# A change to a kernel

A Trainium2 kernel in Tile for eight cores. Each change is traced through the code before it is run; then its result is given, and at the end why.

## The inputs

From the reference program:

~~~python
kernel_name = 'mk_macaron_d1_jaxref_r8_f04208'
~~~

The reference program's inputs, by name, type and shape, before any split over the cores:

~~~text
L0_attn_x: bfloat16 [4, 512, 256]
L0_attn_wq_codes: bfloat16 [256, 2048]
L0_attn_wq_scales: bfloat16 [8, 2048]
L0_attn_bq: bfloat16 [2048]
L0_attn_wk_codes: bfloat16 [256, 2048]
L0_attn_wk_scales: bfloat16 [8, 2048]
L0_attn_bk: bfloat16 [2048]
L0_attn_wv_codes: bfloat16 [256, 2048]
L0_attn_wv_scales: bfloat16 [8, 2048]
L0_attn_bv: bfloat16 [2048]
L0_attn_wo_codes: bfloat16 [2048, 256]
L0_attn_wo_scales: bfloat16 [64, 256]
L0_attn_bo: bfloat16 [256]
L0_ffn_router_w: bfloat16 [64, 256]
L0_ffn_router_bias: bfloat16 [64]
L0_ffn_gate_w: bfloat16 [64, 64, 256]
L0_ffn_up_w: bfloat16 [64, 64, 256]
L0_ffn_down_w: bfloat16 [64, 256, 64]
L0_ffn_sh_gate_w: bfloat16 [2, 256, 256]
L0_ffn_sh_up_w: bfloat16 [2, 256, 256]
L0_ffn_sh_down_w: bfloat16 [2, 256, 256]
~~~

## The kernel

This version passes the check below. Parts that the changes do not touch are left out, as marked.

~~~python
from concourse import mybir, bass
from concourse.masks import make_identity
BF = mybir.dt.bfloat16
F16 = mybir.dt.float16
F32 = mybir.dt.float32
F32R = mybir.dt.float32r
AF = mybir.ActivationFunctionType
ALU = mybir.AluOpType
AX = mybir.AxisListType
GROUPS = [list(range(8))]
ALL = ("core_a", "core_b", "hbm")
SHIFT = 60.0
EPS = 1e-5
BIG = float(2 ** 20)
def input_shard_spec():
    s = {
        "L0_attn_x": (None, ALL, None),
        "L0_ffn_gate_w": (ALL, None, None),
        "L0_ffn_up_w": (ALL, None, None),
        "L0_ffn_down_w": (ALL, None, None),
    }
    for n in "qkv":
        s["L0_attn_w%s_codes" % n] = (None, ALL)
        s["L0_attn_w%s_scales" % n] = (None, ALL)
        s["L0_attn_b%s" % n] = (ALL,)
    return s
def bcast(ap, shape):
    return ap.to_broadcast(shape)
class Kernel:
    def __init__(self, tc, ins, outs, sb, ps):
        self.tc, self.nc, self.ins, self.out, self.sb, self.ps = tc, tc.nc, ins, outs[0], sb, ps
        self.n = 0
        self.todo = []
    def t(self, shape, dt, name):
        self.n += 1
        return self.sb.tile(shape, dt, name="%s_%d" % (name, self.n))
    def tf(self, shape, dt, name, tag=None):
        return self.sbf.tile(shape, dt, name=name, tag=tag or name)
    def bank(self, dt=F32):
        n = 512 if dt == F32 else 1024
        return self.ps.tile([128, n], dt, name="bank_%s" % ("a" if dt == F32 else "b"), tag="bank")
    def warm(self, n):
        p = self.bank()
        for _ in range(n):
            self.nc.tensor.matmul(p[:, :], self.idbf[:], self.wsrc[:], start=True, stop=True)
    def group(self, stream, dsts):
        assert not self.todo
        self.cm = self.tc.collective(replica_groups=GROUPS, shared_outs=dsts, sems=len(dsts), stream=stream)
        self.cc = self.cm.__enter__()
        self.todo = list(self.cc.sems)
    def exchange(self, dst, src, pattern, stream, kind="repeat"):
        if self.todo:
# ... lines 53 to 57 left out
            return
        with self.tc.collective(replica_groups=GROUPS, shared_outs=[dst], sems=1, stream=stream) as cc:
            (r,) = cc.sems
            inc = cc.remote_dma_broadcast_einops(dst, src, remote_sem=r, **{kind: pattern})
            cc.wait_inc(r, inc, acquire=[dst])
    def constants(self):
        nc = self.nc
        self.id32 = self.t([128, 128], F32, "id32")
        make_identity(nc, self.id32[:])
        self.wsrc = self.t([128, 512], BF, "wsrc")
        nc.vector.memset(self.wsrc[:], 0.0)
        self.mhalf = self.t([128, 2], F32, "mhalf")
        nc.vector.memset(self.mhalf[:], -0.5)
        self.negc = self.t([128, 1], F32, "negc")
        nc.vector.memset(self.negc[:], -SHIFT)
        self.ones = self.t([128, 128], BF, "ones")
        nc.vector.memset(self.ones[:], 1.0)
        C = self.t([128, 128], BF, "C")
        nc.vector.memset(C[:], 0.0)
        nc.vector.memset(C[0:64, 64:128], 1.0)
        blk = self.t([128, 128], BF, "blk")
        nc.vector.memset(blk[:], 0.0)
        nc.vector.memset(blk[0:64, 0:64], 1.0)
        nc.vector.memset(blk[64:128, 64:128], 1.0)
        self.dsel = self.t([128, 2, 8], F32, "dsel")
        nc.vector.memset(self.dsel[:], 0.0)
        for g in range(2):
            for q in range(4):
                nc.vector.memset(self.dsel[32 * q:32 * q + 32, g, 4 * g + q:4 * g + q + 1], 1.0)
        self.idbf = self.t([128, 128], BF, "idbf")
        nc.vector.tensor_copy(self.idbf[:], self.id32[:])
        self.id16 = self.t([128, 128], F16, "id16")
        nc.vector.tensor_copy(self.id16[:], self.id32[:])
        tri = self.t([128, 128], BF, "tri")
        nc.gpsimd.affine_select(out=tri[:], in_=blk[:], pattern=[[1, 128]], compare_op=ALU.is_gt, fill=0.0, base=0, channel_multiplier=-1)
        self.C, self.blk, self.tri = C, blk, tri
        self.iotc = self.t([128, 32, 4], BF, "iotc")
        nc.gpsimd.iota(self.iotc[:], pattern=[[1, 32], [0, 4]], base=0, channel_multiplier=0, allow_small_or_imprecise_dtypes=True)
        self.p32 = self.t([128, 1], F32, "p32")
        for q in range(4):
            nc.gpsimd.iota(self.p32[32 * q:32 * q + 32, :], pattern=[[0, 1]], base=0, channel_multiplier=1, allow_small_or_imprecise_dtypes=True)
    def constants2(self):
        self.perm = self.t([128, 4, 32], F32, "perm")
        self.np32 = self.t([128, 1], F32, "np32")
        self.nc.vector.tensor_scalar(out=self.np32[:], in0=self.p32[:], scalar1=-1.0, scalar2=None, op0=ALU.mult)
        self.nc.vector.tensor_copy(self.perm[:], self.id32[:].rearrange("p (c e) -> p e c", c=32))
    def constants3(self):
        self.sel = self.t([64, 64, 32], BF, "sel")
        self.nc.gpsimd.tensor_copy(self.sel[:], self.idbf[0:64, 0:64].unsqueeze(2).to_broadcast([64, 64, 32]))
    def load_first(self):
        nc, ins = self.nc, self.ins
        self.xb = self.t([128, 2, 256], BF, "xb")
        nc.sync.dma_start(out=self.xb[:], in_=ins["L0_attn_x"][:, :, :].rearrange("b i d -> (b i) d").rearrange("(j p) d -> p j d", p=128))
        self.rw = self.t([64, 256], BF, "rw")
        nc.sync.dma_start(out=self.rw[:], in_=ins["L0_ffn_router_w"][:, :])
        self.rbb = self.t([128, 64], BF, "rbb")
        nc.sync.dma_start(out=self.rbb[:], in_=ins["L0_ffn_router_bias"][:].unsqueeze(0).to_broadcast([128, 64]))
        self.sw = {}
        for k in ("gate", "up"):
            self.load_shared(k)
        self.sT = {}
    def load_shared(self, k):
        w = self.t([128, 4, 256], BF, "s" + k)
        self.nc.sync.dma_start(out=w[:], in_=self.ins["L0_ffn_sh_%s_w" % k][:, :, :].rearrange("s (c p) d -> p (s c) d", p=128))
        self.sw[k] = w
    def load_expert(self):
        nc, ins = self.nc, self.ins
        self.gw = self.tf([128, 4, 256], BF, "gw")
        self.uw = self.tf([128, 4, 256], BF, "uw")
        nc.vector.memset(self.gw[:, 0, 0:1], 0.0)
        for w, k in ((self.gw, "gate"), (self.uw, "up")):
            nc.sync.dma_start(out=w[:], in_=ins["L0_ffn_%s_w" % k][:, :, :].rearrange("(q e) f d -> (e f) q d", e=2))
        self.dw = self.tf([128, 2, 4, 2, 64], BF, "dw")
        for k in range(2):
            for g in range(2):
                nc.sync.dma_start(out=self.dw[:, k, :, g, :], in_=ins["L0_ffn_down_w"][4 * g:4 * g + 4, k * 128:(k + 1) * 128, :].rearrange("e p f -> p e f"))
        self.load_shared("down")
    def load_attn(self):
        nc, ins = self.nc, self.ins
        self.wc, self.ws, self.bias = {}, {}, {}
        for n in "qkv":
            c = self.t([128, 2, 256], BF, "wc" + n)
            nc.sync.dma_start(out=c[:], in_=ins["L0_attn_w%s_codes" % n][:, :].rearrange("(k p) f -> p k f", p=128))
            s = self.t([128, 2, 256], BF, "ws" + n)
            for k in range(2):
                nc.sync.dma_start(out=s[:, k, :], in_=ins["L0_attn_w%s_scales" % n][4 * k:4 * k + 4, :].unsqueeze(1).to_broadcast([4, 32, 256]))
            self.wc[n], self.ws[n] = c, s
            b = self.t([128, 2], BF, "b" + n)
            nc.sync.dma_start(out=b[:], in_=ins["L0_attn_b%s" % n][:].rearrange("(h p) -> p h", p=128), allow_slow_non_contiguous=True)
            self.bias[n] = b
        self.bvr = self.t([128, 256], BF, "bvr")
        nc.sync.dma_start(out=self.bvr[:], in_=ins["L0_attn_bv"][:].unsqueeze(0).to_broadcast([128, 256]))
        self.woc = self.tf([128, 16, 256], BF, "woc")
        nc.sync.dma_start(out=self.woc[:], in_=ins["L0_attn_wo_codes"][:, :].rearrange("(h p) d -> p h d", p=128))
        self.wos = self.tf([128, 16, 256], BF, "wos")
        for blk in range(4):
            nc.sync.dma_start(out=self.wos[32 * blk:32 * blk + 32], in_=ins["L0_attn_wo_scales"][:, :].rearrange("(h k) d -> k h d", k=4)[blk].unsqueeze(0).to_broadcast([32, 16, 256]))
        self.bob = self.t([128, 256], BF, "bob")
        nc.sync.dma_start(out=self.bob[:], in_=ins["L0_attn_bo"][:].unsqueeze(0).to_broadcast([128, 256]))
    def prep_router(self):
        nc = self.nc
        p = self.bank(BF)
        for k in range(2):
            nc.tensor.transpose(p[:, k * 64:k * 64 + 64], self.rw[:, k * 128:(k + 1) * 128], self.idbf[0:64, 0:64])
        self.rwTb = self.t([128, 2, 64], BF, "rwTb")
        nc.scalar.copy(self.rwTb[:], p[:, 0:128].rearrange("p (k e) -> p k e", k=2))
        self.rwT = self.t([128, 2, 64], F32, "rwT")
    def prep_router2(self):
        nc = self.nc
        p = self.bank()
        for k in range(2):
            nc.tensor.matmul(p[:, 0:64], self.ones[:], self.rwTb[:, k, :], start=(k == 0), stop=(k == 1))
        self.sumR = self.t([128, 64], F32, "sumR")
        nc.scalar.copy(self.sumR[:], p[:, 0:64])
        self.rb = self.t([128, 64], F32, "rb")
        nc.vector.tensor_copy(self.rb[:], self.rbb[:])
    def prep_gu(self, i):
        nc = self.nc
        if i == 0:
            self.gu = self.t([128, 2, 8, 128], BF, "gu")
        w = (self.gw, self.uw)[i]
        p = self.bank(BF)
        for q in range(4):
            for k in range(2):
                nc.tensor.transpose(p[:, (q * 2 + k) * 128:(q * 2 + k) * 128 + 128], w[:, q, k * 128:(k + 1) * 128], self.idbf[:])
        for k in range(2):
            nc.scalar.copy(
                self.gu[:, k, :, i * 64:i * 64 + 64].rearrange("p (q e) f -> p q e f", q=4),
                p[:, :].rearrange("p (q k e f) -> p q k e f", q=4, k=2, e=2)[:, :, k],
            )
    def prep_dT(self):
        nc = self.nc
        self.dT = self.t([128, 4, 256], BF, "dT")
        p = self.bank(BF)
        for e in range(4):
            for k in range(2):
                nc.tensor.transpose(p[:, (e * 2 + k) * 128:(e * 2 + k) * 128 + 128], self.dw[:, k, e].rearrange("p g f -> p (g f)"), self.idbf[:])
        nc.scalar.copy(self.dT[:].rearrange("p e d -> p (e d)"), p[:, :])
    def prep_sumW(self):
        nc = self.nc
        q0 = self.bank()
        for e in range(8):
            g, e4 = divmod(e, 4)
            for k in range(2):
                nc.tensor.matmul(q0[32 * e4:32 * e4 + 32, g * 128:g * 128 + 128], self.ones[:, 0:32], self.gu[:, k, e, :], start=(k == 0), stop=(k == 1), tile_position=(0, 32 * e4))
        self.sumW = self.t([128, 2, 128], F32, "sumW")
        nc.scalar.copy(self.sumW[:].rearrange("p g f -> p (g f)"), q0[:, 0:256])
    def prep_shared(self, key):
        nc = self.nc
        w = self.sw[key]
        o = self.t([128, 4, 256], BF, "sT" + key)
        p = self.bank(BF)
        for c in range(4):
            for k in range(2):
                nc.tensor.transpose(p[:, (c * 2 + k) * 128:(c * 2 + k) * 128 + 128], w[:, c, k * 128:(k + 1) * 128], self.idbf[:])
        if key == "down":
            for s in range(2):
                nc.scalar.copy(
                    o[:, s * 2:s * 2 + 2, :].rearrange("p k (c d) -> p k c d", c=2),
                    p[:, s * 512:(s + 1) * 512].rearrange("p (c k d) -> p k c d", c=2, k=2),
                )
        else:
            ov = o[:].rearrange("p c d -> p (c d)").rearrange("p (k c f) -> p k c f", k=2, c=4)
            nc.scalar.copy(ov, p[:, :].rearrange("p (c k f) -> p k c f", c=4, k=2))
        self.sT[key] = o
    def prep_attn(self):
        nc = self.nc
        self.W, self.WR = {}, {}
        for n in "qkv":
            w = self.t([128, 2, 256], F16, "W" + n)
            nc.vector.tensor_tensor(out=w[:], in0=self.wc[n][:], in1=self.ws[n][:], op=ALU.mult)
            self.W[n] = w
            r = self.tf([128, 2, 256], F32R, "WR" + n, tag={"q": "gw", "k": "uw", "v": "dw"}[n])
            nc.scalar.copy(r[:], w[:])
            self.WR[n] = r
        self.bf = {}
        for n in "qkv":
            b = self.t([128, 2], F32, "bf" + n)
            nc.vector.tensor_copy(b[:], self.bias[n][:])
            self.bf[n] = b
        self.bvb = self.t([128, 256], F32, "bvb")
        nc.vector.tensor_copy(self.bvb[:], self.bvr[:])
        self.bigr = self.t([128, 128], F32R, "bigr")
        nc.vector.tensor_scalar(out=self.bigr[:], in0=self.ones[:], scalar1=BIG, scalar2=None, op0=ALU.mult)
        self.tiny = self.t([128, 1], F32, "tiny")
        nc.vector.memset(self.tiny[:], 1e-33)
    def prep_wo(self):
        nc = self.nc
        self.Wo = self.t([128, 16, 256], F32R, "Wo")
        for h in range(16):
            nc.gpsimd.tensor_tensor(out=self.Wo[:, h], in0=self.woc[:, h], in1=self.wos[:, h], op=ALU.mult)
    def f_begin(self, x, first):
        self.fx, self.first = x, first
        t = self.tf
        self.f_st, self.f_mv = t([128, 2, 6], F32, "st"), t([128, 2, 2], F32, "mv")
        self.f_ve, self.f_rstd, self.f_negm = t([128, 2], F32, "ve"), t([128, 2], F32, "rstd"), t([128, 2], F32, "negm")
        self.f_xt = [t([128, 2, 128], BF if first else F32, "xt%d" % j) for j in range(2)]
        self.f_T, self.f_Lb, self.f_e = t([128, 2, 64], F32, "T"), t([128, 2, 64], F32, "Lb"), t([128, 2, 64], F32, "e")
        self.f_em, self.f_nm = t([128, 2, 64], F32, "em"), t([128, 2, 64], F32, "nm")
        self.f_m8, self.f_mx = t([128, 2, 8], F32, "m8"), t([128, 2], F32, "mx")
        self.f_nmx, self.f_ss, self.f_rs = t([128, 2], F32, "nmx"), t([128, 2], F32, "ss"), t([128, 2], F32, "rs")
        self.f_pay = [t([128, 8, 10], F32, "pay%d" % j) for j in range(2)]
        self.f_v = [t([128, 8, 10], F32, "v%d" % j) for j in range(2)]
        self.f_xall = [t([128, 8, 256], BF if first else F16, "xall%d" % j) for j in range(2)]
        self.f_x16 = t([128, 2, 256], F16, "x16")
        self.f_xT16 = t([128, 2, 256], F16, "xT16")
        self.f_hs = t([128, 4, 256], F16, "hs")
        self.f_mk = [t([128, 8, 8], BF, "mk%d" % j) for j in range(2)]
        self.f_tot = [t([128, 8], BF, "tot%d" % j) for j in range(2)]
        self.f_far = [t([128, 8, 8], F32, "far%d" % j) for j in range(2)]
        self.f_posm = [t([128, 8, 8], BF, "posm%d" % j) for j in range(2)]
        self.f_posb = [t([128, 8, 8], BF, "posb%d" % j) for j in range(2)]
        self.f_ex = [t([128, 2, 8, 10], F16, "ex%d" % j) for j in range(2)]
        self.f_oh = t([128, 16, 256], BF, "oh")
        self.f_posT = t([64, 256], BF, "posT")
        self.f_comb = t([128, 16, 256], F16, "comb")
        self.f_xo = self.t([128, 2, 256], F32, "xo") if first else t([128, 2, 256], BF, "xo2")
    def f_stats(self, j):
        nc, x = self.nc, self.fx
        nc.vector.bn_stats(out=self.f_st[:, j, :], in_=x[:, j, :])
        nc.vector.bn_aggr(out=self.f_mv[:, j, :], in_=self.f_st[:, j, :])
        nc.vector.tensor_scalar(out=self.f_ve[:, j:j + 1], in0=self.f_mv[:, j, 1:2], scalar1=EPS, scalar2=None, op0=ALU.add)
        nc.vector.tensor_scalar(out=self.f_negm[:, j:j + 1], in0=self.f_mv[:, j, 0:1], scalar1=-1.0, scalar2=None, op0=ALU.mult)
    def f_rstd_op(self, js):
        c = slice(js[0], js[-1] + 1)
        self.nc.gpsimd.tensor_tensor(out=self.f_rstd[:, c], in0=self.f_ve[:, c], in1=self.mhalf[:, c], op=ALU.pow)
    def f_send_x(self, j):
        src = self.fx[:, j, :] if self.first else self.f_x16[:, j, :]
        self.exchange(self.f_xall[j][:], src, "R p f -> S p R f", "x%d" % j)
    def f_norm16(self, j, eng=None):
        (eng or self.nc.vector).tensor_scalar(out=self.f_x16[:, j, :], in0=self.fx[:, j, :], scalar1=self.f_mv[:, j, 0:1], scalar2=self.f_rstd[:, j:j + 1], op0=ALU.subtract, op1=ALU.mult)
    def f_norm16s(self, j):
        nm = self.tf([128, 1], F32, "nmr")
        self.nc.gpsimd.tensor_tensor(out=nm[:], in0=self.f_negm[:, j:j + 1], in1=self.f_rstd[:, j:j + 1], op=ALU.mult)
        self.nc.scalar.activation(out=self.f_x16[:, j, :], in_=self.fx[:, j, :], func=AF.Identity, scale=self.f_rstd[:, j:j + 1], bias=nm[:, 0:1])
    def f_tr_x(self, j, p=None, copy=None):
        nc = self.nc
        p = p or self.bank(BF if self.first else F32)
        for k in range(2):
            nc.tensor.transpose(p[:, k * 128:(k + 1) * 128], self.fx[:, j, k * 128:(k + 1) * 128], (self.idbf if self.first else self.id32)[:])
        (copy or nc.scalar.copy)(self.f_xt[j][:].rearrange("p k n -> p (k n)"), p[:, 0:256])
    def f_router_mm(self, js):
        nc = self.nc
        self.f_pl = self.bank()
        rw = self.rwTb if self.first else self.rwT
        for j in js:
            for k in range(2):
                nc.tensor.matmul(self.f_pl[:, j * 64:j * 64 + 64], self.f_xt[j][:, k, :], rw[:, k, :], start=(k == 0), stop=(k == 1))
    def f_top(self, js):
        self.f_top_a(js)
        self.f_top_a2(js)
        self.f_top_e(js)
        self.f_top_b(js)
    def f_top_a(self, js, between=None):
        nc = self.nc
        c = slice(js[0], js[-1] + 1)
        T, Lb = self.f_T, self.f_Lb
        for j in js:
            nc.vector.scalar_tensor_tensor(out=T[:, j], in0=self.sumR[:], scalar=self.f_negm[:, j:j + 1], in1=self.f_pl[:, j * 64:j * 64 + 64], op0=ALU.mult, op1=ALU.add)
        nc.vector.tensor_reduce(out=self.f_mx[:, c], in_=T[:, c], axis=AX.X, op=ALU.max)
        if between:
            between()
        for j in js:
            nc.vector.scalar_tensor_tensor(out=Lb[:, j], in0=T[:, j], scalar=self.f_rstd[:, j:j + 1], in1=self.rb[:], op0=ALU.mult, op1=ALU.add)
        nc.vector.scalar_tensor_tensor(out=self.f_nmx[:, c], in0=self.f_mx[:, c], scalar=-1.0, in1=self.f_rstd[:, c], op0=ALU.mult, op1=ALU.mult)
    def f_top_a2(self, js):
        nc, Lb = self.nc, self.f_Lb
        for j in js:
            nc.vector.max(out=self.f_m8[:, j, :], in_=Lb[:, j, :])
        for j in js:
            nc.vector.tensor_scalar(out=self.f_nm[:, j], in0=Lb[:, j], scalar1=self.f_m8[:, j, 3:4], scalar2=-1.0, op0=ALU.is_ge, op1=ALU.add)
    def f_top_e(self, js):
        for j in js:
            self.nc.scalar.activation(out=self.f_e[:, j], in_=self.f_T[:, j], func=AF.Exp, scale=self.f_rstd[:, j:j + 1], bias=self.f_nmx[:, j:j + 1])
    def f_top_b(self, js):
        nc, Lb = self.nc, self.f_Lb
        c = slice(js[0], js[-1] + 1)
        for j in js:
            nc.vector.scalar_tensor_tensor(out=self.f_em[:, j], in0=Lb[:, j], scalar=self.f_m8[:, j, 3:4], in1=self.f_e[:, j], op0=ALU.is_ge, op1=ALU.mult, accum_out=self.f_ss[:, j:j + 1])
        nc.vector.reciprocal(self.f_rs[:, c], self.f_ss[:, c])
        for j in js:
            nc.vector.scalar_tensor_tensor(out=self.f_pay[j][:, :, 0:8], in0=self.f_em[:, j].rearrange("p (s e) -> p s e", s=8), scalar=self.f_rs[:, j:j + 1],
                                           in1=self.f_nm[:, j].rearrange("p (s e) -> p s e", s=8), op0=ALU.mult, op1=ALU.add)
    def f_pay_extra(self, j):
        nc = self.nc
        if self.first:
            nc.gpsimd.tensor_copy(self.f_pay[j][:, :, 8], self.f_rstd[:, j:j + 1].to_broadcast([128, 8]))
        nc.gpsimd.tensor_copy(self.f_pay[j][:, :, 9], self.f_negm[:, j:j + 1].to_broadcast([128, 8]))
    def f_send_r(self, j):
        self.exchange(self.f_v[j][:], self.f_pay[j][:], "R p S f -> S p R f", "r%d" % j, "rearrange")
    def f_tr_x16(self, js):
        self.f_tr_x16_mm(js)
        self.f_tr_x16_cp(js)
    def f_tr_x16_mm(self, js):
        self.f_pt = self.bank(F16)
        for j in js:
            for k in range(2):
                self.nc.tensor.transpose(self.f_pt[:, (j * 2 + k) * 128:(j * 2 + k + 1) * 128], self.f_x16[:, j, k * 128:(k + 1) * 128], self.id16[:])
    def f_tr_x16_cp(self, js, copy=None):
        for j in js:
            (copy or self.nc.vector.tensor_copy)(self.f_xT16[:, :, j * 128:(j + 1) * 128], self.f_pt[:, j * 256:(j + 1) * 256].rearrange("p (k n) -> p k n", k=2))
    def f_shared_up(self, c2, js):
        nc = self.nc
        n0, n1 = js[0] * 128, (js[-1] + 1) * 128
        n = n1 - n0
        wv = {k: self.sT[k][:].rearrange("p c d -> p (c d)").rearrange("p (k f) -> p k f", k=2) for k in ("gate", "up")}
        pgs, pus = self.bank(), self.bank()
        for pt, key in ((pgs, "gate"), (pus, "up")):
            for c in range(2):
                for k in range(2):
# ... lines 368 to 370 left out
    def s_shared_mm(self, j):
        wv = {k: self.sT[k][:].rearrange("p c d -> p (c d)").rearrange("p (k f) -> p k f", k=2) for k in ("gate", "up")}
        self.f_sh[j] = [self.bank(), self.bank()]
        for pt, key in zip(self.f_sh[j], ("gate", "up")):
            for c in range(4):
                for k in range(2):
                    self.nc.tensor.matmul(pt[:, c * 128:(c + 1) * 128], wv[key][:, k, c * 128:(c + 1) * 128], self.f_xT16[:, k, j * 128:(j + 1) * 128], start=(k == 0), stop=(k == 1))
    def s_shared_out(self, j, func):
        pg, pu = self.f_sh[j]
        self.f_sg[j], self.f_su[j] = self.tf([128, 512], F32, "ths%d" % j), self.sbr.tile([128, 512], F32, name="as%d" % j, tag="rl")
        self.nc.scalar.activation(out=self.f_sg[j][:], in_=pg[:, :], func=func)
        self.nc.scalar.activation(out=self.f_su[j][:], in_=pu[:, :], func=AF.Copy, scale=0.5)
    def s_shared_mul(self, j):
        v = [t[:].rearrange("p (c n) -> p c n", c=4) for t in (self.f_sg[j], self.f_su[j])]
        self.nc.gpsimd.tensor_tensor(out=self.f_hs[:, :, j * 128:(j + 1) * 128], in0=v[0], in1=v[1], op=ALU.mult)
# ... lines 386 to 401 left out
    def f_pos(self, j):
        self.f_pos_a(j)
        self.f_pos_mm(j)
        self.f_pos_b(j)
    def f_pos_a(self, j):
        nc = self.nc
        v, mk, tot, far = self.f_v[j], self.f_mk[j], self.f_tot[j], self.f_far[j]
        nc.vector.tensor_scalar(out=mk[:], in0=v[:, :, 0:8], scalar1=0.0, scalar2=None, op0=ALU.is_ge)
        with nc.allow_low_precision("counts of at most 8 are exact"):
            nc.vector.tensor_reduce(out=tot[:], in_=mk[:].rearrange("p r e -> p e r"), axis=AX.X, op=ALU.add)
        nc.vector.tensor_scalar(out=far[:], in0=v[:, :, 0:8], scalar1=0.0, scalar2=1000.0, op0=ALU.is_lt, op1=ALU.mult)
# ... lines 413 to 423 left out
    def f_pos_b(self, j):
        self.nc.vector.tensor_tensor(out=self.f_posm[j][:], in0=self.f_pp[:, 0:64].rearrange("p (r e) -> p r e", r=8), in1=self.f_far[j][:], op=ALU.add)
    def f_send_p(self, j):
        self.exchange(self.f_posb[j][:], self.f_posm[j][:], "R p S f -> S p R f", "p%d" % j, "rearrange")
    def f_ex_op(self, j, eng=None):
        eng, ex = eng or self.nc.vector, self.f_ex[j]
        eng.tensor_copy(ex[:, 0], self.f_v[j][:])
        eng.tensor_tensor(out=ex[:, 1], in0=self.f_v[j][:], in1=ex[:, 0], op=ALU.subtract)
    def f_onehot(self, j, i):
        self.nc.vector.tensor_tensor(
            out=self.f_oh[:, j * 8 + 4 * i:j * 8 + 4 * i + 4].rearrange("p t (g c e) -> p (t g) c e", g=2, c=32),
            in0=self.f_posm[j][:, 4 * i:4 * i + 4].rearrange("p t (g e) -> p (t g) e", g=2).unsqueeze(2).to_broadcast([128, 8, 32, 4]),
            in1=self.iotc[:].unsqueeze(1).to_broadcast([128, 8, 32, 4]), op=ALU.is_equal)
    def f_gather_begin(self, n):
        self.f_g, self.f_gi, self.f_gn = [self.bank() for _ in range(4)], 0, n
# ... lines 439 to 501 left out
        py = [self.bank(), self.bank()]
# ... lines 503 to 515 left out
    def s_begin(self, grouped=True):
        self.f_po, self.oall = [None, None], self.tf([128, 2, 8, 256], BF, "oall", tag="woc")
        self.f_yall = [self.tf([128, 8, 2, 256], F16, "yall%d" % j) for j in range(2)]
        if grouped:
            self.group("B", [self.f_xall[1][:], self.f_v[1][:], self.f_posb[1][:], self.f_yall[0][:, :, 0, :], self.f_yall[0][:, :, 1, :]])
    def s_fin_dst(self, j, b2):
        return self.oall[64 * b2:64 * b2 + 64, j]
    def s_gather_begin(self):
        self.f_g = [self.bank() for _ in range(3)]
    def s_gather(self, j, rs):
        for r in rs:
            for k in range(2):
                self.nc.tensor.matmul(self.f_g[k][:, 0:256], self.f_xall[j][:, r, k * 128:(k + 1) * 128], self.f_oh[:, j * 8 + r], start=(r == 0), stop=(r == 7))
    def s_gather_ex(self, j):
        for c in range(2):
            for r in range(8):
                self.nc.tensor.matmul(self.f_g[2][:, c * 20:c * 20 + 20], self.f_oh[:, j * 8 + r, c * 128:(c + 1) * 128], self.f_ex[j][:, :, r, :], start=(r == 0), stop=(r == 7))
    def s_xg(self, j, second=None):
        self.f_xg = self.tf([128, 2, 256], F16, "xg%d" % j)
        self.nc.scalar.copy(self.f_xg[:, 0, :], self.f_g[0][:, 0:256])
        (second or self.nc.vector.tensor_copy)(self.f_xg[:, 1, :], self.f_g[1][:, 0:256])
    def s_up(self):
        nc, xg = self.nc, self.f_xg
        self.f_pg = pg = self.bank()
        for g in range(2):
            for e4 in range(4):
                for k in range(2):
                    nc.tensor.matmul(pg[32 * e4:32 * e4 + 32, g * 128:g * 128 + 128], xg[:, k, g * 128 + e4:(g + 1) * 128:4], self.gu[:, k, 4 * g + e4, :], start=(k == 0), stop=(k == 1), tile_position=(0, 32 * e4))
    def s_exs(self):
        self.f_exs = self.tf([128, 2, 10], F32, "exs2")
        self.nc.vector.tensor_reduce(out=self.f_exs[:], in_=self.f_g[2][:, 0:40].rearrange("p (c i f) -> p c f i", c=2, i=2), axis=AX.X, op=ALU.add)
    def s_perm(self):
        self.f_pe = self.bank()
        self.nc.tensor.matmul(self.f_pe[:, 0:20], self.perm[:].rearrange("p e c -> p (e c)"), self.f_exs[:].rearrange("p g c -> p (g c)"), start=True, stop=True)
    def s_w(self):
        nc = self.nc
        wd = self.tf([128, 2, 8], F32, "wd")
        self.f_w = self.tf([128, 2], F32, "wsl")
        nc.vector.tensor_tensor(out=wd[:], in0=self.f_pe[:, 0:20].rearrange("p (g c) -> p g c", g=2)[:, :, 0:8], in1=self.dsel[:], op=ALU.mult)
        nc.vector.tensor_reduce(out=self.f_w[:], in_=wd[:], axis=AX.X, op=ALU.add)
    def s_th(self):
        self.f_th = self.tf([128, 2, 64], F32, "th")
        self.nc.scalar.activation(out=self.f_th[:], in_=self.f_pg[:, 0:256].rearrange("p (g f) -> p g f", g=2)[:, :, 0:64], func=AF.Silu)
    def s_hh(self):
        nc = self.nc
        self.f_hh = self.tf([128, 2, 64], F16, "hh2")
        nc.vector.scalar_tensor_tensor(out=self.f_hh[:], in0=self.f_th[:], scalar=0.5, in1=self.f_pg[:, 0:256].rearrange("p (g f) -> p g f", g=2)[:, :, 64:128], op0=ALU.mult, op1=ALU.mult)
    def s_tr(self):
        self.s_tr_mm()
        self.s_tr_cp()
    def s_tr_mm(self):
        self.f_ph = self.bank(F16)
        self.nc.tensor.transpose(self.f_ph[:, 0:128], self.f_hh[:].rearrange("p g f -> p (g f)"), self.id16[:])
    def s_tr_cp(self):
        self.f_hT = self.tf([128, 128], F16, "hT2")
        self.nc.vector.tensor_copy(self.f_hT[:], self.f_ph[:, 0:128])
# ... lines 572 to 588 left out
    def s_combine_shared(self, j, first=False, last=True):
        if first:
            self.f_po[j] = self.bank()
        for c in range(4):
            self.nc.tensor.matmul(self.f_po[j][:, 0:256], self.f_hs[:, c, j * 128:(j + 1) * 128], self.sT["down"][:, c, :], start=(first and c == 0), stop=(last and c == 3))
    def s_fin(self, j):
        self.f_add(j)
        for b2 in range(2):
            self.exchange(self.s_fin_dst(j, b2), self.f_xo[64 * b2:64 * b2 + 64, j, :], "R p f -> S p R f", "fin%d%d" % (j, b2))
    def f_comb_pos(self, js):
        self.f_comb_pos_mm(js)
        self.f_comb_pos_cp(js)
    def f_comb_pos_mm(self, js):
        self.f_pq = self.bank(BF)
        for j in js:
            self.nc.tensor.transpose(self.f_pq[0:64, j * 128:(j + 1) * 128], self.f_posb[j][:].rearrange("p r e -> p (r e)"), self.idbf[:])
    def f_comb_pos_cp(self, js):
        n = slice(js[0] * 128, (js[-1] + 1) * 128)
        self.nc.vector.tensor_copy(self.f_posT[:, n], self.f_pq[0:64, n])
    def f_comb_op(self, qs, js, eng="v"):
        for h in self.f_comb_sel(qs, js):
            self.f_comb_eq(h, eng)
# ... lines 611 to 623 left out
    def f_comb_eq(self, h, eng):
# ... lines 625 to 630 left out
        else:
            d = self.sbr.tile([128, 512], F32, name="dpos", tag="s1")
            nc.scalar.activation(out=d[:], in_=pr[:, :], func=AF.Abs, bias=self.np32[:, 0:1])
            nc.scalar.activation(out=out, in_=d[:].rearrange("p (q n) -> p q n", q=per), func=AF.Relu, scale=-1.0, bias=1.0)
    def f_comb_start(self):
        nc = self.nc
        self.f_po = [self.bank(), self.bank()]
        for j in range(2):
            for c in range(4):
                nc.tensor.matmul(self.f_po[j][:, 0:256], self.f_hs[:, c, j * 128:(j + 1) * 128], self.sT["down"][:, c, :], start=(c == 0), stop=False)
    def f_comb_mm(self, j, g, i=0, last=False):
        for r in range(8):
            self.nc.tensor.matmul(self.f_po[j][:, 0:256], self.f_comb[:, 2 * r + g, j * 128:(j + 1) * 128], self.f_yall[i][:, r, g, :], start=False, stop=(last and r == 7))
    def f_add(self, j):
        self.nc.vector.tensor_tensor(out=self.f_xo[:, j, :], in0=self.f_po[j][:, 0:256], in1=self.fx[:, j, :], op=ALU.add)
    def ffn1(self):
        nc = self.nc
        B = (0, 1)
# ... lines 649 to 695 left out
        def fill0():
            self.f_comb_pos(B)
            cs.extend(self.f_comb_sel((0, 6), B))
        def fill1():
            self.f_comb_eq(cs[0], "s")
        def fill2():
            self.f_comb_eq(cs[2], "v")
# ... lines 703 to 716 left out
        self.f_comb_mm(0, 1, 1, True)
        self.prep_attn()
        return self.f_xo
    def f_store(self, oall):
        nc = self.nc
        for j in range(2):
            for b2 in range(2):
                (nc.sync if b2 else nc.scalar).dma_start(out=self.out[2 * j + b2].rearrange("(r i) d -> i r d", r=8), in_=oall[b2 * 64:b2 * 64 + 64, j])
    def guard_flag(self):
        nc = self.nc
        ok = self.tf([128, 8], F32, "gok")
        cnt = self.tf([128, 1], F32, "gcnt")
        nc.vector.tensor_scalar(out=ok[:], in0=self.accR[:], scalar1=1e27, scalar2=None, op0=ALU.is_le)
        nc.vector.scalar_tensor_tensor(out=ok[:], in0=self.accP[:], scalar=1e30, in1=ok[:], op0=ALU.is_le, op1=ALU.mult, accum_out=cnt[:, 0:1])
        nc.vector.tensor_scalar(out=self.f_pay[1][:, :, 8], in0=cnt[:, 0:1].to_broadcast([128, 8]), scalar1=7.5, scalar2=None, op0=ALU.is_lt)
    def guard_sum(self):
        nc = self.nc
        col = self.tf([128, 1], BF, "gcol")
        with nc.allow_low_precision("a small count is exact"):
            nc.vector.tensor_reduce(out=col[:], in_=self.f_v[1][:, :, 8], axis=AX.X, op=ALU.add)
        p = self.bank()
        nc.tensor.matmul(p[0:1, 0:1], col[:], self.ones[:, 0:1], start=True, stop=True)
        self.flag = self.t([1, 1], mybir.dt.int32, "flag")
        nc.vector.tensor_scalar(out=self.flag[:], in0=p[0:1, 0:1], scalar1=0.5, scalar2=None, op0=ALU.is_gt)
    def exact_unit(self, b, hh):
        nc = self.nc
        Q, K, V = self.qk[b, hh, "q"], self.qk[b, hh, "k"], self.V2[b % 2]
        scale = 128.0 ** -0.5
        PT = self.sbr.tile([128, 4, 512], F32R, name="PT", tag="P")
        for q in range(4):
            c = slice(q * 128, (q + 1) * 128)
            s = self.bank()
            if b == 0:
                nc.tensor.matmul(s[:, :], Q[:, 0, c], K[:, 0, :], start=True, stop=False)
                nc.tensor.matmul(s[:, :], Q[:, 1, c], K[:, 0, :], start=False, stop=False)
                nc.tensor.matmul(s[:, :], Q[:, 0, c], K[:, 1, :], start=False, stop=True)
            else:
                nc.tensor.matmul(s[:, :], Q[:, c], K[:, :], start=True, stop=True)
            mx = self.sbr.tile([128, 4], F32, name="emx", tag="emx")
            nc.vector.tensor_reduce(out=mx[:, 0:1], in_=s[:, :], axis=AX.X, op=ALU.max)
            nc.vector.tensor_scalar(out=mx[:, 1:2], in0=mx[:, 0:1], scalar1=-scale, scalar2=None, op0=ALU.mult)
            p = self.sbr.tile([128, 512], F32, name="ep", tag="rl")
            nc.scalar.activation(out=p[:], in_=s[:, :], func=AF.Exp, scale=scale, bias=mx[:, 1:2], accum_out=mx[:, 2:3])
            nc.vector.reciprocal(mx[:, 3:4], mx[:, 2:3])
            nc.vector.tensor_scalar(out=p[:], in0=p[:], scalar1=mx[:, 3:4], scalar2=None, op0=ALU.mult)
            t = self.bank()
            for k in range(4):
                nc.tensor.transpose(t[:, k * 128:(k + 1) * 128], p[:, k * 128:(k + 1) * 128], self.id32[:])
            nc.vector.tensor_copy(PT[:, :, c], t[:, :].rearrange("p (k q) -> p k q", k=4))
        po = self.bank()
        for t in range(4):
            nc.tensor.matmul(po[:, :], V[:, t, hh, :], PT[:, t, :], start=(t == 0), stop=(t == 3))
        os_ = self.sbr.tile([128, 8, 64], F32R, name="osend", tag="osend")
        nc.vector.tensor_copy(os_[:].rearrange("p r i -> p (r i)"), po[:, :])
        self.exchange(self.orec[b // 2][:, :, hh, b % 2, :], os_[:], "R p S f -> S p R f", "o%d" % hh, "rearrange")
    def exact(self):
        B = (0, 1)
        self.orec = [self.tf([128, 8, 2, 2, 64], F32R, "orec%d" % j, tag=("woc", "wos")[j]) for j in B]
        for j in B:
            self.attn_norm(j)
        for b in range(4):
            for hh in range(2):
                self.attn_proj(b, hh)
            for hh in range(2):
                self.exact_unit(b, hh)
        for j in B:
            self.attn_out(j)
        self.f_begin(self.a_xo, False)
        self.s_begin(False)
        for j in B:
            self.f_tr_x(j)
            self.f_stats(j)
            self.f_rstd_op((j,))
        self.f_router_mm(B)
        for j in B:
            self.f_norm16(j)
            self.f_send_x(j)
            self.f_pay_extra(j)
            self.nc.gpsimd.memset(self.f_pay[j][:, :, 8], 0.0)
        self.f_top(B)
        for j in B:
            self.f_send_r(j)
        self.f_tr_x16(B)
        for c2 in range(2):
            self.f_shared_act(self.f_shared_up(c2, B))
        for j in B:
            self.f_pos(j)
            self.f_send_p(j)
            self.f_onehot(j, 0)
            self.f_onehot(j, 1)
            self.f_ex_op(j)
        self.f_comb_pos(B)
        self.f_comb_op((0, 16), B, "v")
        for j in B:
            self.s_gather_begin()
            self.s_gather(j, range(8))
            self.s_gather_ex(j)
            self.s_xg(j)
            self.s_up()
            self.s_exs()
            self.s_perm()
            self.s_th()
            self.s_w()
            self.s_hh()
            self.s_tr()
            self.s_dn(j)
            self.s_combine(j)
            self.s_combine_shared(j)
            self.s_fin(j)
        self.f_store(self.oall)
    def attn_begin(self, x):
        self.ax = x
        self.a_mv = self.tf([128, 2, 2], F32, "amv")
        self.a_st = self.tf([128, 2, 6], F32, "ast")
        self.a_rstd = self.tf([128, 2], F32, "arstd")
        self.a_ve = self.tf([128, 2], F32, "ave")
        self.a_xn = self.tf([128, 2, 256], F32, "axn")
        self.xbo = self.t([128, 2, 256], F32, "xbo")
        self.a_xo = self.t([128, 2, 256], F32, "axo")
        self.hall = [None] * 4
        self.orec = [self.tf([128, 8, 2, 2, 64], F32R, "orec%d" % j, tag=("woc", "wos")[j]) for j in range(2)]
        self.accP = self.t([128, 8], F32, "accP")
        self.accR = self.t([128, 8], F32, "accR")
        self.V2 = [self.t([128, 4, 2, 128], F32R, "V%d" % i) for i in range(2)]
        self.qk, self.P, self.sr, self.po, self.pl, self.rl = {}, {}, {}, {}, {}, {}
    def attn_stats(self, j):
        nc, x = self.nc, self.ax
        mv, rstd, xn = self.a_mv, self.a_rstd, self.a_xn
        nc.vector.bn_stats(out=self.a_st[:, j, :], in_=x[:, j, :])
        nc.vector.bn_aggr(out=mv[:, j, :], in_=self.a_st[:, j, :])
        nc.vector.tensor_scalar(out=self.a_ve[:, j:j + 1], in0=mv[:, j, 1:2], scalar1=EPS, scalar2=None, op0=ALU.add)
        nc.gpsimd.tensor_tensor(out=rstd[:, j:j + 1], in0=self.a_ve[:, j:j + 1], in1=self.mhalf[:, 0:1], op=ALU.pow)
    def attn_norm(self, j):
        nc, x = self.nc, self.ax
        mv, rstd, xn = self.a_mv, self.a_rstd, self.a_xn
        nc.vector.tensor_scalar(out=xn[:, j, :], in0=x[:, j, :], scalar1=mv[:, j, 0:1], scalar2=rstd[:, j:j + 1], op0=ALU.subtract, op1=ALU.mult)
        p = self.bank()
        for k in range(2):
            nc.tensor.transpose(p[:, k * 128:(k + 1) * 128], xn[:, j, k * 128:(k + 1) * 128], self.id32[:])
        pv = p[:, 0:256].rearrange("p (k b i) -> p k b i", k=2, b=2)
        for b2 in range(2):
            b = 2 * j + b2
            src = pv[:, :, b2, :]
            if b >= 2:
                hs = self.tf([128, 2, 64], F32R, "hsend%d" % b)
                nc.scalar.copy(hs[:], src)
                ha = self.tf([128, 2, 8, 64], F32R, "hall%d" % b, tag=("yall0", "yall1")[b - 2])
                self.exchange(ha[:], hs[:], "R p f i -> S p f R i", "h0")
                self.hall[b] = ha
                continue
            hs = [self.tf([128, 2, 64], F16, "hsend%d%d" % (l, b)) for l in range(2)]
            nc.scalar.copy(hs[0][:], src)
            if b == 1:
                nc.scalar.preload_act_table_set("natural_log_exp_and_others")
            nc.vector.tensor_tensor(out=hs[1][:], in0=src, in1=hs[0][:], op=ALU.subtract)
            ha = self.tf([128, 2, 2, 8, 64], F16, "hall%d" % b, tag=("oh", "xall1")[b])
            for l in range(2):
                self.exchange(ha[:, l], hs[l][:], "R p f i -> S p f R i", "h%d" % l)
            self.hall[b] = ha
        nc.gpsimd.tensor_tensor(out=self.xbo[:, j], in0=x[:, j], in1=self.bob[:], op=ALU.add)
    def attn_proj(self, b, hh):
        nc, ha = self.nc, self.hall[b]
        full = b < 2
        if full:
            hr = self.tf([128, 2, 256], F32R, "hr%d" % hh, tag=("ths0", "as0")[hh])
            (nc.gpsimd if b else nc.vector).tensor_tensor(
                out=hr[:].rearrange("p k (r i) -> p k r i", r=4), in0=ha[:, 0, :, hh * 4:hh * 4 + 4, :], in1=ha[:, 1, :, hh * 4:hh * 4 + 4, :], op=ALU.add)
        for n in "kq":
            p = self.bank()
            if full:
                for i in range(4):
                    nc.tensor.matmul(p[:, :], self.W[n][:, i % 2, hh * 128:(hh + 1) * 128], ha[:, i // 2, i % 2].rearrange("p r i -> p (r i)"), start=(i == 0), stop=(i == 3))
            else:
                for k in range(2):
                    nc.tensor.matmul(p[:, :], self.WR[n][:, k, hh * 128:(hh + 1) * 128], ha[:, k].rearrange("p r i -> p (r i)"), start=(k == 0), stop=(k == 1))
            bias = self.bf[n][:, hh:hh + 1]
            if b == 0:
                o = self.sbr.tile([128, 2, 512], F16, name="qk" + n, tag="qk" + n)
                nc.scalar.activation(out=o[:, 0], in_=p[:, :], func=AF.Identity, bias=bias)
                nc.vector.scalar_tensor_tensor(out=o[:, 1], in0=p[:, :], scalar=bias, in1=o[:, 0], op0=ALU.add, op1=ALU.subtract)
            else:
                o = self.sbr.tile([128, 512], F32R, name="qk" + n, tag="qk" + n)
                nc.vector.tensor_scalar(out=o[:], in0=p[:, :], scalar1=bias, scalar2=None, op0=ALU.add)
            self.qk[b, hh, n] = o
        V = self.V2[b % 2]
        p = self.bank()
        for tt in range(2):
            t = hh * 2 + tt
            if full:
                for k in range(2):
                    nc.tensor.matmul(p[:, tt * 256:(tt + 1) * 256], hr[:, k, tt * 128:(tt + 1) * 128], self.WR["v"][:, k, :], start=(k == 0), stop=(k == 1))
            else:
                for k in range(2):
                    nc.tensor.matmul(p[:, tt * 256:(tt + 1) * 256], ha[:, k, 2 * t:2 * t + 2, :].rearrange("p r i -> p (r i)"), self.WR["v"][:, k, :], start=(k == 0), stop=(k == 1))
        nc.vector.tensor_tensor(out=V[:, hh * 2:hh * 2 + 2].rearrange("p t h d -> p t (h d)"), in0=p[:, :].rearrange("p (t f) -> p t f", t=2),
                                in1=self.bvb[:].unsqueeze(1).to_broadcast([128, 2, 256]), op=ALU.add)
    def attn_scores(self, b, hh, hook=None):
        nc = self.nc
        Q, K = self.qk[b, hh, "q"], self.qk[b, hh, "k"]
        P = self.sbr.tile([128, 4, 512], F32R, name="P", tag="P")
        for t in range(4):
            s = self.bank()
            c = slice(t * 128, (t + 1) * 128)
            if b == 0:
                nc.tensor.matmul(s[:, :], K[:, 0, c], Q[:, 0, :], start=True, stop=False)
                nc.tensor.matmul(s[:, :], K[:, 0, c], Q[:, 1, :], start=False, stop=False)
                nc.tensor.matmul(s[:, :], K[:, 1, c], Q[:, 0, :], start=False, stop=True)
            else:
                nc.tensor.matmul(s[:, :], K[:, c], Q[:, :], start=True, stop=True)
            nc.scalar.activation(out=P[:, t, :], in_=s[:, :], func=AF.Exp, scale=128.0 ** -0.5, bias=self.negc[:, 0:1])
            if hook and t == 0:
                hook()
        self.P[b, hh] = P
    def attn_sum(self, b, hh):
        nc, P = self.nc, self.P[b, hh]
        s1 = self.sbr.tile([128, 512], F32, name="s1", tag="s1")
        s2 = self.sbr.tile([128, 512], F32, name="s2", tag="rl")
        sr = self.sbr.tile([128, 512], F32R, name="sr", tag="sr")
        Pf = P[:].bitcast(F32)
        nc.gpsimd.tensor_tensor(out=s1[:], in0=Pf[:, 0, :], in1=Pf[:, 1, :], op=ALU.add)
        nc.vector.tensor_tensor(out=s2[:], in0=Pf[:, 2, :], in1=Pf[:, 3, :], op=ALU.add)
        nc.vector.tensor_tensor(out=sr[:], in0=s1[:], in1=s2[:], op=ALU.add)
        self.sr[b, hh] = sr
    def attn_av(self, b, hh, ts=range(4)):
        nc, P, V = self.nc, self.P[b, hh], self.V2[b % 2]
        if ts[0] == 0:
            self.po[b, hh] = self.bank()
        for t in ts:
            nc.tensor.matmul(self.po[b, hh][:, :], V[:, t, hh, :], P[:, t, :], start=(t == 0), stop=(t == 3))
    def attn_tail(self, b, hh):
        self.attn_tail_mm(b, hh)
        self.attn_tail_a(b, hh)
        self.attn_tail_b(b, hh)
    def attn_tail_mm(self, b, hh):
        self.pl[b, hh] = pl = self.bank()
        if (b, hh) in self.sr:
            self.nc.tensor.matmul(pl[:, :], self.bigr[:], self.sr[b, hh][:], start=True, stop=True)
        else:
            for t in range(4):
                self.nc.tensor.matmul(pl[:, :], self.bigr[:], self.P[b, hh][:, t, :], start=(t == 0), stop=(t == 3))
    def attn_tail_a(self, b, hh):
        nc = self.nc
        u = b * 2 + hh
        self.rl[b, hh] = rl = self.sbr.tile([128, 512], F32, name="rl", tag="rl")
        nc.scalar.activation(out=rl[:], in_=self.pl[b, hh][:, :], func=AF.Ln, scale=1.0 / BIG, bias=self.tiny[:, 0:1], accum_out=self.accP[:, u:u + 1])
        nc.scalar.activation(out=rl[:], in_=rl[:], func=AF.Exp, scale=-1.0, accum_out=self.accR[:, u:u + 1])
    def attn_tail_b(self, b, hh):
        os_ = self.sbr.tile([128, 8, 64], F32R, name="osend", tag="osend")
        self.nc.vector.tensor_tensor(out=os_[:].rearrange("p r i -> p (r i)"), in0=self.po[b, hh][:, :], in1=self.rl[b, hh][:], op=ALU.mult)
        self.exchange(self.attn_dst(b, hh), os_[:], "R p S f -> S p R f", "o%d" % hh, "rearrange")
    def attn_dst(self, b, hh):
        return self.orec[b // 2][:, :, hh, b % 2, :]
    def attn_out(self, j):
        self.attn_out_mm(j, (0, 1))
        self.attn_out_add(j)
    def attn_out_mm(self, j, hhs):
        nc = self.nc
        if hhs[0] == 0:
            self.a_po = self.bank()
        for hh in hhs:
            for r in range(8):
                nc.tensor.matmul(self.a_po[:, 0:256], self.orec[j][:, r, hh].rearrange("p b i -> p (b i)"), self.Wo[:, 2 * r + hh, :], start=(hh == 0 and r == 0), stop=(hh == 1 and r == 7))
    def attn_out_add(self, j):
        self.nc.vector.tensor_tensor(out=self.a_xo[:, j, :], in0=self.a_po[:, 0:256], in1=self.xbo[:, j, :], op=ALU.add)
    def attention(self, x):
        self.attn_begin(x)
        self.f_add(0)
        self.attn_stats(0)
        self.f_add(1)
        self.warm(6)
        self.attn_norm(0)
        self.warm(6)
        self.attn_stats(1)
        self.attn_proj(0, 0)
        self.attn_norm(1)
        self.attn_proj(0, 1)
        for u in range(6):
            b, hh = divmod(u, 2)
            self.attn_scores(b, hh)
            self.attn_sum(b, hh)
            if u:
                self.attn_tail(*divmod(u - 1, 2))
            self.attn_proj(b + 1, hh)
            self.attn_av(b, hh)
    def tail(self):
        nc, B = self.nc, (0, 1)
        vec = nc.vector
        self.attn_scores(3, 0)
        self.attn_sum(3, 0)
        self.attn_tail_mm(2, 1)
        self.attn_tail_a(2, 1)
        self.attn_out(0)
        self.attn_tail_b(2, 1)
        self.f_begin(self.a_xo, False)
        self.group("A", [self.attn_dst(3, 0), self.f_v[0][:], self.attn_dst(3, 1), self.f_xall[0][:], self.f_posb[0][:]])
        pre = []
        self.attn_scores(3, 1, lambda: pre.append(self.bank()))
        self.f_tr_x(0, pre[0], vec.tensor_copy)
        self.f_stats(0)
        self.f_rstd_op((0,))
        self.f_pay_extra(0)
        nc.gpsimd.memset(self.f_pay[0][:, :, 8], 0.0)
        self.attn_tail_mm(3, 0)
        self.attn_tail_a(3, 0)
        self.attn_av(3, 0, range(2))
        self.f_router_mm((0,))
        self.attn_av(3, 0, range(2, 4))
        self.attn_tail_mm(3, 1)
        self.f_sh, self.f_sg, self.f_su = {}, {}, {}
        self.f_top_a((0,), lambda: self.f_norm16(0))
        self.f_top_e((0,))
        self.attn_tail_a(3, 1)
        self.f_tr_x16_mm((0,))
        self.attn_tail_b(3, 0)
        self.f_tr_x16_cp((0,))
        self.f_top_a2((0,))
        self.f_top_b((0,))
        self.f_send_r(0)
        self.attn_av(3, 1)
        self.attn_tail_b(3, 1)
        self.f_send_x(0)
        self.s_shared_mm(0)
        self.s_shared_out(0, AF.Copy)
        self.guard_flag()
        self.f_pos_a(0)
        self.attn_out_mm(1, (0,))
        self.f_pos_mm(0)
        self.f_pos_b(0)
        self.f_send_p(0)
        self.f_ex_op(0, nc.gpsimd)
        self.f_onehot(0, 0)
        self.attn_out_mm(1, (1,))
        self.s_gather_begin()
        self.attn_out_add(1)
        self.s_gather(0, range(2))
        self.f_tr_x(1)
        self.f_stats(1)
        self.f_rstd_op((1,))
        self.f_onehot(0, 1)
        self.s_gather(0, range(2, 4))
        self.f_router_mm((1,))
        self.s_gather(0, range(4, 8))
        self.f_comb_pos_mm((0,))
        self.s_begin()
        self.f_norm16s(1)
        self.f_send_x(1)
        self.f_pay_extra(1)
        self.f_tr_x16_mm((1,))
        self.s_gather_ex(0)
        self.f_top_a((1,))
        self.f_top_e((1,))
        self.s_xg(0, nc.scalar.copy)
        nc.scalar.preload_act_table_set("silu_and_others")
        self.f_top_a2((1,))
        self.f_tr_x16_cp((1,))
        self.f_top_b((1,))
        self.f_send_r(1)
        self.f_comb_pos_cp((0,))
        self.s_exs()
        self.s_up()
        self.s_shared_mm(1)
        self.s_th()
        self.s_shared_out(1, AF.Silu)
        self.f_pos_a(1)
        self.f_ex_op(1, nc.gpsimd)
        self.f_pos_mm(1)
        self.s_perm()
        c0 = self.f_comb_sel((0, 4), (0,))
        self.f_comb_eq(c0[0], "s")
        self.s_hh()
        self.f_pos_b(1)
        self.f_send_p(1)
        self.s_tr_mm()
        c = self.f_comb_sel((4, 12), (0,))
        nc.scalar.activation(out=self.f_sg[0][:], in_=self.f_sg[0][:], func=AF.Silu)
        self.s_shared_mul(0)
        self.f_onehot(1, 0)
        self.f_onehot(1, 1)
        self.s_tr_cp()
        self.s_w()
        self.s_gather_begin()
        self.s_gather(1, range(6))
        self.s_dn(0)
        self.s_shared_mul(1)
        self.f_comb_eq(c[0], "v")
        self.f_comb_eq(c[1], "v")
        self.s_gather(1, range(6, 8))
        self.s_gather_ex(1)
        self.s_xg(1)
        self.s_exs()
        c = self.f_comb_sel((12, 16), (0,))
        self.f_comb_pos_mm((1,))
        self.f_comb_pos_cp((1,))
        self.f_comb_eq(c[0], "v")
        self.s_up()
        self.s_perm()
        c = self.f_comb_sel((0, 8), (1,))
        self.s_th()
        self.s_hh()
        self.s_tr()
        self.s_w()
        self.s_combine(0, (0,), range(3))
        self.group("C", [self.f_yall[1][:, :, g, :] for g in B] + [self.s_fin_dst(j, b2) for j in B for b2 in B])
        self.s_dn(1)
        self.f_comb_eq(c[0], "v")
        self.f_comb_eq(c[1], "s")
        c = self.f_comb_sel((8, 16), (1,))
        self.f_comb_eq(c[0], "v")
        self.f_comb_eq(c[1], "s")
        self.s_combine(0, (0,), range(3, 8))
        self.s_combine(0, (1,))
        self.s_combine_shared(0, False, True)
        self.s_fin(0)
        self.s_combine_shared(1, True, False)
        self.s_combine(1, (0,), shared=True)
        self.s_combine(1, (1,), last=True, shared=True)
        self.s_fin(1)
        self.guard_sum()
        self.f_store(self.oall)
    def run(self):
        nc, tc = self.nc, self.tc
        E = mybir.EngineType
        with tc.manual_schedule(engines={E.PE, E.Activation, E.DVE, E.SP}):
            nc.scalar.preload_act_table_set("exp_and_others")
            self.load_first()
            self.constants()
            x1 = self.ffn1()
            self.prep_wo()
            self.attention(x1)
        with tc.manual_schedule(engines={E.PE, E.Activation, E.DVE, E.SP, E.Pool}):
            self.tail()
        bad = nc.values_load(self.flag[:], min_val=0, max_val=1)
        with tc.If(bad != 0):
            self.exact()
def kernel(tc, ins, outs):
    with tc.sbuf_pool(name="sb", bufs=1) as sb, tc.sbuf_pool(name="sbf", bufs=1) as sbf, tc.sbuf_pool(name="sbr", bufs=2) as sbr, tc.psum_pool(name="ps", bufs=8) as ps:
        k = Kernel(tc, ins, outs, sb, ps)
        k.sbr, k.sbf = sbr, sbf
        k.run()
~~~

## The check

Each version is built for the chip and then run in the instruction-level simulator with its race detector on. The run must end, and the outputs must be finite and agree with the reference within bounds. A version can fail by a data race, a semaphore race, a deadlock, NaN or inf, wrong values, a read of memory that it has not written, or a refusal by the build. The simulator fills memory that was never written with NaN and refuses most reads of bytes that still belong to an earlier tile. Tile gives a tile its slot at its first write; tiles of one tag take their slots in the order in which the code first writes them, while other ready work may be reordered; a deadlock over slots is found when the kernel is built. The race detector takes semaphore waits and drains, with what follows from them, as order. Queue order serves between TensorE's matmuls and transposes, except in the row-tile case below; on another engine it does not order a compute instruction's write after an earlier compute instruction's read, whatever the distance. It also counts as data races, when nothing orders them, two engines on one PSUM bank and 32-partition quadrant, reads included; two matmuls from different row tiles of one tiling mode into one bank and quadrant; and two Pool instructions in which different Q7 cores both read or both write the same 16 partitions, the cores being counted from each operand's start partition. A wait on an engine's compute instruction covers its earlier compute instructions. Most reads of SBUF or PSUM bytes last written under another tensor's name are refused, padding included.

## Change 1, to the kernel above

~~~diff
--- before.py
+++ after.py
@@ -241,10 +241,11 @@
         nc.vector.tensor_scalar(out=self.bigr[:], in0=self.ones[:], scalar1=BIG, scalar2=None, op0=ALU.mult)
         self.tiny = self.t([128, 1], F32, "tiny")
         nc.vector.memset(self.tiny[:], 1e-33)
-    def prep_wo(self):
-        nc = self.nc
-        self.Wo = self.t([128, 16, 256], F32R, "Wo")
-        for h in range(16):
+    def prep_wo(self, hs):
+        nc = self.nc
+        if 0 in hs:
+            self.Wo = self.t([128, 16, 256], F32R, "Wo")
+        for h in hs:
             nc.gpsimd.tensor_tensor(out=self.Wo[:, h], in0=self.woc[:, h], in1=self.wos[:, h], op=ALU.mult)
     def f_begin(self, x, first):
         self.fx, self.first = x, first
@@ -834,7 +835,6 @@
         self.xbo = self.t([128, 2, 256], F32, "xbo")
         self.a_xo = self.t([128, 2, 256], F32, "axo")
         self.hall = [None] * 4
-        self.orec = [self.tf([128, 8, 2, 2, 64], F32R, "orec%d" % j, tag=("woc", "wos")[j]) for j in range(2)]
         self.accP = self.t([128, 8], F32, "accP")
         self.accR = self.t([128, 8], F32, "accR")
         self.V2 = [self.t([128, 4, 2, 128], F32R, "V%d" % i) for i in range(2)]
@@ -987,8 +987,11 @@
         self.attn_norm(0)
         self.warm(6)
         self.attn_stats(1)
+        self.prep_wo(range(10))
         self.attn_proj(0, 0)
         self.attn_norm(1)
+        self.prep_wo(range(10, 16))
+        self.orec = [self.tf([128, 8, 2, 2, 64], F32R, "orec%d" % j, tag=("woc", "wos")[j]) for j in range(2)]
         self.attn_proj(0, 1)
         for u in range(6):
             b, hh = divmod(u, 2)
@@ -1141,7 +1144,7 @@
             self.load_first()
             self.constants()
             x1 = self.ffn1()
-            self.prep_wo()
+        with tc.manual_schedule(engines={E.PE, E.Activation, E.DVE, E.SP, E.Pool}):
             self.attention(x1)
         with tc.manual_schedule(engines={E.PE, E.Activation, E.DVE, E.SP, E.Pool}):
             self.tail()
~~~

### Trace

1. The hunks, in order.
 - `prep_wo(self, hs)`: creates `Wo` ([128,16,256] F32R, pool `sb`) only if `0 in hs`, then loops over `hs` on Pool.
 - `attn_begin`: the `orec` list (tags `woc`, `wos`, bufs 1) is removed.
 - `attention`: `prep_wo(range(10))` goes in after `attn_stats(1)`. `prep_wo(range(10, 16))` and the `orec` list go in after `attn_norm(1)`.
 - `run`: the `prep_wo()` call is dropped. `attention` moves into a second manual schedule, whose engine set also holds `E.Pool`.

2. Coverage of `Wo`. The first call has h = 0..9, and `0 in range(10)` is true, so the tile is made. The second has h = 10..15; 0 is absent, so the same tile is kept. h = 0, 5, 9, 10 and 15 are each written once, 16 slices in all. The first reader is `attn_out(0)` in `tail`, using `self.Wo[:, 2 * r + hh, :]` with index 0..15. `exact` reads it later still. All bytes are written under that name first.

3. Operands of the Pool multiply: `woc` and `wos` are BF in SBUF and the output is F32R in SBUF. There is no PSUM operand. Each instruction covers partitions 0..127 from start partition 0 and writes a different slice, so each Q7 core stays on its own 16 partitions. Among the neighbours are the `pow` of `attn_stats(1)` (writes `a_rstd`) and the `xbo` add; neither shares bytes with `Wo`.

4. Is `orec` used before its new place? `attn_stats`, `attn_norm(0)`, `attn_proj(0,0)` and `attn_norm(1)` name `hall`, `xbo`, `qk` and `V2`, never `orec`. The first use is `attn_dst(0,0)` in `attn_tail_b`, reached at u = 1. The list exists by then. `exact` makes its own list.

5. Tag `woc`: before `exact`, the occupants are `woc`, then `orec0`, then `oall` from `s_begin`. A slot is given at first write, so the `tile()` call's position matters little. `orec0` is first written by the exchange of unit (0,0) at u = 1. All sixteen reads of `woc` are traced before it. Had the second half of `prep_wo` stood after the u loop, Pool order and the slot wait would form a cycle; here they do not. `wos` and `orec1` follow the same pattern, with `orec1` first written for b = 2.

6. Can a peer's write reach `orec0` while this core still reads `woc`? The destination is declared in `shared_outs=[dst]`, and the write waits for peers' ready signals. The slot's release depends on every accessor of `woc`, including h = 10..15. The release therefore now hangs on later Pool work, but it is still tracked.

7. Does the in-order Pool queue form a cycle? Its traced order is: pow(0), xbo(0), pow(1), Wo 0..9, xbo(1), Wo 10..15, then for u = 0 the `s1` add and `hr0` of `attn_proj(1,0)`. For u = 1 it is `s1`, then `hr1`. For u = 2..5 it is `s1` alone, since `full` is false for b + 1 = 2 and 3.
 - pow(0) needs `a_ve`, written by DVE just before.
 - Wo needs only the loads issued by `load_attn`.
 - `s1` at u = 0 needs the exps of `attn_scores(0,0)`, traced earlier.
 - `hr0` needs `hall1`, sent in `attn_norm(0)`, and the `ths0` slot, whose previous reader is the V matmul of `attn_proj(0,0)`.
 Every wait points backwards in the trace. At u = 5, `s1` takes a two-slot tag whose user two back was read by `sr` at u = 3, also earlier.

8. Exchanges: do their Pool parts, if any, stall across cores? The grouped part of `exchange` is left out; the printed ungrouped branch sends and then waits. Eight cores run one trace, with the `h0`, `h1`, `o0` and `o1` collectives in the same order. A send needs slots released by earlier accessors: `oh`, `xall1`, `yall0` and `yall1` held `ffn1` data, traced before `attention`. In a blocking order, every core still reaches each send before the matching wait.

9. Split of the schedule: `f_add(0)` and `f_add(1)` read `f_po` banks filled in `ffn1` under another block. These are RAW dependencies on tiles, and Tile tracks them by access history. The bank order on PE is unchanged, because `prep_wo` takes no bank. `ffn1` is partly left out; its last printed lines are `f_comb_mm(0, 1, 1, True)` and `prep_attn()`, neither touching `Wo`.

10. Space: `Wo` has the same size and pool as before, and `orec` keeps its tags. No new tag appears. Values are the same products, read after all writes.

11. Weighing. No fault followed from the printed lines. The riskiest new access is the write of `orec0` over `woc` while Pool may still be multiplying. It is closed by `prep_wo(range(10, 16))` standing before u = 1's `attn_tail_b`, together with the slot release. The remaining doubt is how the builder places collective work on an ordered Pool queue. The forecast is that the version passes.

Verdict before the run: it passes the check (chance of passing: 83 in 100).

### Result

The version passed the check.

## Why change 1 passed

A near version deadlocked:

~~~text
concourse.bass_interp.DeadlockException: Deadlock detected!
Tile orec0_819 (needed by I-1048, InstRemoteDMABroadcastHostgenTriggerAnt from kernel.py::59) is waiting for a slot of tag 'woc' of pool 'sbf' (bufs=1); all of that tag's slots are held by woc_346.
If the tiles on a line above must be live at the same time, raise bufs= for their tag or give some of them another tag.
Core 0, ins I-1049, InstRegisterAlu from kernel.py::59 deadlocked waiting for instruction I-1048, InstRemoteDMABroadcastHostgenTriggerAnt from kernel.py::59 to start in instruction I-1049
[cut]
~~~

From that version to this one:

~~~diff
--- before.py
+++ after.py
@@ -836,5 +836,4 @@
         self.a_xo = self.t([128, 2, 256], F32, "axo")
         self.hall = [None] * 4
-        self.orec = [self.tf([128, 8, 2, 2, 64], F32R, "orec%d" % j, tag=("woc", "wos")[j]) for j in range(2)]
         self.accP = self.t([128, 8], F32, "accP")
         self.accR = self.t([128, 8], F32, "accR")
@@ -989,6 +988,9 @@
         self.warm(6)
         self.attn_stats(1)
+        self.prep_wo(range(10))
         self.attn_proj(0, 0)
         self.attn_norm(1)
+        self.prep_wo(range(10, 16))
+        self.orec = [self.tf([128, 8, 2, 2, 64], F32R, "orec%d" % j, tag=("woc", "wos")[j]) for j in range(2)]
         self.attn_proj(0, 1)
         for u in range(6):
@@ -996,6 +998,4 @@
             self.attn_scores(b, hh)
             self.attn_sum(b, hh)
-            if u < 4:
-                self.prep_wo(range(4 * u, 4 * u + 4))
             if u:
                 self.attn_tail(*divmod(u - 1, 2))
~~~

The easiest place to break was tag `woc` of `sbf`, which has one slot. `orec0` takes it at its first write, the exchange in `attn_tail_b(0, 0)` at u = 1. That write needs every reader of `woc` finished, and the readers are the sixteen Pool multiplies of `prep_wo`. Pool is now in the manual set, so it keeps the written order.

`self.prep_wo(range(10, 16))`, placed ahead of the u loop, keeps this right. With `range(10)` before it, all sixteen reads are queued before the first send into `orec0`.

The near version had `if u < 4: self.prep_wo(range(4 * u, 4 * u + 4))` in the loop. Only h = 0..7 were queued when u = 1 reached `attn_tail`, and h = 8..15 came at u = 2 and 3. Its message says `orec0_819`, needed by the broadcast trigger I-1048, waits for a slot held by `woc_346`, with I-1049 waiting for I-1048. The trigger's engine is not printed. It likely sits on Pool, ahead of the multiplies that would free the slot. The deciding rules are the slot taken at first write, from the check's text, and the kept order, from the code's `manual_schedule`. Moving the `orec` list is likely immaterial, since a `tile()` call takes no slot (not run alone).

On a chip. No chip run of this version is shown, and a pass in the simulator leaves that open.

The trace in hindsight. The forecast was right. Step 5 decided it: all sixteen reads of `woc` precede the exchange at u = 1. It also named in advance the kind of cycle the near version met, though for a later placement, after the loop. Step 8 is loose where it says that the printed branch "sends and then waits": `cc.wait_inc` by default only declares the count and holds no engine; this core's later accesses of the `acquire` buffers wait for it. Step 7 lists only Pool compute; the exchange triggers that likely share that queue are taken up in step 8 under "Pool parts, if any". Step 8 rested on the printed ungrouped branch of `exchange`, which `attention` takes if the left-out part of `ffn1` leaves `todo` empty, and steps 7 and 9 rested on `ffn1`, where the call of `load_attn` is not printed. The pass settles the doubt of step 11 about collective work on an ordered Pool queue, for this simulated build.

To carry over. When an engine joins the manual schedule and work that reads a one-slot tile is moved on it, count how many of those reads stand before the first write of the tag's next tile, and check that none follows a send or instruction that waits for that slot.
